# A change to a kernel

A Trainium2 kernel in raw Bass. Each change is traced through the code before it is run; then its result is given, and at the end why.

## The inputs

The reference program's inputs, by name, type and shape:

~~~text
x: float32 [8, 256, 512]
cond_2048: float32 [8, 512]
L0_cond_Wq: float32 [256, 256]
L0_cond_Wk: float32 [256, 256]
L0_cond_Wv: float32 [256, 256]
L0_cond_b: float32 [1]
L0_ffn_gate_W_packed: int32 [4096, 256]
L0_ffn_gate_scales: float32 [4096, 16]
L0_ffn_up_W_packed: int32 [4096, 256]
L0_ffn_up_scales: float32 [4096, 16]
L0_ffn_down_W_packed: int32 [512, 2048]
L0_ffn_down_scales: float32 [512, 128]
~~~

## The kernel

This version passes the check below. Parts that the changes do not touch are left out, as marked.

~~~python
from contextlib import ExitStack
import concourse.bass as bass
from concourse import mybir
P = 128
B, C, T = 8, 256, 512
F = 4096
NHEAD, DH = 16, 16
CK = C // P
TT = T // P
BLOCK = 32
QUADS = NHEAD // 4
UNIT_HEADS = P // DH
SEED_ROW = 64
MAX_ROW = 96
STACK_ROWS = 98
SEED_Q = 1024.0
MASK_K = 32768.0
MAX_K = 16.0
SCORE_SCALE = DH ** -0.5
Y_SCALE = 64.0
W_SCALE = 64.0
I_SCALE = 64.0
CODE_SCALE = 2.0 ** 14
GROUPS = 4
# ... lines 25 to 31 stand in the diff
    ALU, ACT, AX = mybir.AluOpType, mybir.ActivationFunctionType, mybir.AxisListType
    ctx = ExitStack()
    with ctx:
        def sb(name, shape, dt):
            return ctx.enter_context(nc.sbuf_tensor(name, shape, dt))
        def ps(name, shape, dt):
            return ctx.enter_context(nc.psum_tensor(name, shape, dt))
        def sem(name):
            return ctx.enter_context(nc.semaphore(name))
        y_hi = sb("y_hi", [P, TT, B * C], f16)
        y_lo = sb("y_lo", [P, TT, B * C], f16)
        w_even = [sb("w_even_hi", [P, UNITS, 2, WORDS], f16), sb("w_even_lo", [P, UNITS, 2, WORDS], f16)]
        dq_packed = sb("dq_packed", [P, WORDS], u32)
        dq_scales = sb("dq_scales", [P, WORDS], f32)
        dq_code = sb("dq_code", [P, WORDS], u32)
        dq_sign = sb("dq_sign", [P, WORDS], u32)
        dq_mag = sb("dq_mag", [P, WORDS], u32)
        dq_w = sb("dq_w", [P, 2, WORDS], f32)
        big = sb("big", [P, 8192], f32)
        p_exp = big[:, :].rearrange("p (a h k q) -> p a h k q", a=2, h=4, k=2)
        acc = big[:, :].rearrange("p (r h) -> p r h", h=T)
        wide = sb("wide", [P, 2 * UNITS * 2 * WORDS], f16)
        half = UNITS * 2 * WORDS
        w_odd = [wide[:, i * half:(i + 1) * half].rearrange("p (u e w) -> p u e w", u=UNITS, e=2) for i in range(2)]
        stack = NHEAD * T
        q_stack = wide[:, 0:stack].rearrange("p (h q) -> p h q", q=T)
        k_stack = wide[:, stack:2 * stack].rearrange("p (h q) -> p h q", q=T)
        v_words = TT * NHEAD * 32
        v_rows = wide[:, 2 * stack:2 * stack + 2 * v_words].bitcast(f32).rearrange(
            "p (k h d) -> p k h d", k=TT, h=NHEAD)
        parts = wide[:, 2 * stack + 2 * v_words:].rearrange("p (u n q) -> p u n q", u=2, q=T)
        qk = [[[parts[:, u, 2 * s + i, :] for i in range(2)] for u in range(2)] for s in range(2)]
        weights = [w_even, w_odd]
        small = sb("small", [P, 2560], f32)
        x_in = small[:, 0:1024].rearrange("p (k t) -> p k t", k=CK)
        w_proj = [small[:, 1024 + i * 512:1024 + (i + 1) * 512].rearrange("p (k o) -> p k o", k=CK) for i in range(3)]
        gelu = small[:, 0:1024].rearrange("p (i t) -> p i t", i=2)
        inter = small[:, 1024:2048].rearrange("p (i t) -> p i t", i=2)
# ... lines 70 to 76 stand in the diff
        any_now = sb("any_now", [P, 1], f32)
        in_hi = sb("in_hi", [P, 2, T], f16)
        in_lo = sb("in_lo", [P, 2, T], f16)
        mask_all = big[:, 0:B * T]
        mask_b = big[0:B, 4096:4608]
        mask_s = big[0:B, 4608:5120]
        any_b = big[0:B, 5120:5121]
        bias_b = big[0:B, 5121:5122]
        bias_s = big[0:B, 5122:5123]
        bias_hi = big[0:B, 5124:5125].bitcast(f16)[:, 0:1]
        bias_lo = big[0:B, 5125:5126]
        seed = big[0:B, 5632:5632 + 768].bitcast(f16).rearrange("b (r t) -> b r t", r=3)
        seed_dram = nc.dram_tensor("seed_rows", [B, 3, T], f16, kind="Internal").ap()
        qk_dram = nc.dram_tensor("qk_parts", [2, 4, P, T], f16, kind="Internal").ap()
        psum = ps("psum", [P, 8, 512], f32)
        p_score, p_max, p_av, p_misc = psum[:, 0:4, :], psum[:, 4:6, :], psum[:, 6, :], psum[:, 7, :]
        p_gate, p_up, p_out = [psum[:, 0, :], psum[:, 2, :]], [psum[:, 1, :], psum[:, 3, :]], psum[:, 4:8, :]
        consts_in = sem("consts_in")
        ident_in = sem("ident_in")
        setup = sem("setup")
# ... lines 97 to 100 left out
        qk_proj = sem("qk_proj")
        qk_hi = sem("qk_hi")
        qk_lo = sem("qk_lo")
        v_proj = sem("v_proj")
        v_ready = sem("v_ready")
        qk_out = [sem("qk_out0"), sem("qk_out1")]
        stack_in = [sem("stack_in0"), sem("stack_in1")]
        max_mm = sem("max_mm")
        max_red = sem("max_red")
        max_t = sem("max_t")
        max_hi_s = sem("max_hi_s")
        max_lo_s = sem("max_lo_s")
        max_in = sem("max_in")
        score_mm = sem("score_mm")
        exp_done = sem("exp_done")
        av_done = sem("av_done")
        av_out = sem("av_out")
        y_t = sem("y_t")
        y_rec_s = sem("y_rec_s")
        y_norm = sem("y_norm")
        y_hi_s = sem("y_hi_s")
# ... lines 122 to 127 stand in the diff
        gate_mm = sem("gate_mm")
        up_mm = sem("up_mm")
        gelu_s = sem("gelu_s")
        inter_s = sem("inter_s")
        in_hi_s = sem("in_hi_s")
        in_lo_s = sem("in_lo_s")
        down_mm = sem("down_mm")
        sum_mm = sem("sum_mm")
        acc_add = sem("acc_add")
        stored = sem("stored")
# ... lines 138 to 162 stand in the diff
                    body(0, 0)
                with eng.Fori(1 if g == 0 else 0, CHUNKS) as t:
                    body(g, t)
        def wait_apart(eng, spare, sem, value):
            eng.wait_ge(sem, value)
            eng.reg_mov(spare, 0)
        def unit_of(w, u):
            return w[:, u] if isinstance(u, int) else w[:, bass.ds(u, 1)].rearrange("p u e w -> p (u e) w")
# ... lines 171 to 178 stand in the diff
            sp.wait_ge(qk_lo, 4 * b + 2 * u + 2)
            sp.dma_start(qk_dram[u].rearrange("n p q -> p n q"), parts[:, u]).then_inc(qk_out[u], 16)
        def fill_stack(sp, b, u, first):
            sp.wait_ge(qk_out[u], 16 * b + 16)
            if not first:
                sp.wait_ge(score_mm, 32 * (b - 1) + 16 * u + 16)
            heads = slice(u * UNIT_HEADS, (u + 1) * UNIT_HEADS)
            for side, (dst, order) in enumerate(((q_stack, (0, 0, 1, 1)), (k_stack, (0, 1, 0, 1)))):
                for j, i in enumerate(order):
                    sp.dma_start(dst[j * DH:(j + 1) * DH, heads, :],
                                 qk_dram[u, 2 * side + i].rearrange("(h r) q -> r h q", r=DH)).then_inc(stack_in[u], 16)
            sp.dma_start(k_stack[SEED_ROW:SEED_ROW + 3, heads, :],
                         seed_dram[b].unsqueeze(1).broadcast_to([3, UNIT_HEADS, T])).then_inc(stack_in[u], 16)
        def move_max(sp, b, g):
            sp.wait_ge(max_lo_s, 4 * b + g + 1)
# ... lines 194 to 212 stand in the diff
                dve.wait_ge(dq_step, done + 1)
                nc.vector.tensor_scalar(dq_sign[:, :], dq_code[:, :], 12, 0x80008000, ALU.logical_shift_left,
                                        ALU.bitwise_and).then_inc(dq_step, 1)
            elif k == 2:
                nc.vector.tensor_scalar(dq_mag[:, :], dq_code[:, :], 9, 0x0E000E00, ALU.logical_shift_left,
                                        ALU.bitwise_and).then_inc(dq_step, 1)
            elif k == 3:
# ... lines 220 to 233 stand in the diff
                sp.dma_start(w_proj[i], w.rearrange("(k p) o -> p k o", p=P)).then_inc(consts_in, 16)
            load_x(sp, 0)
            sp.dma_start(mask_all, mask.rearrange("b t -> (b t)").partition_broadcast(P)).then_inc(consts_in, 16)
            sp.dma_start(mask_b, mask).then_inc(consts_in, 16)
            sp.dma_start(bias_b, bias.partition_broadcast(B)).then_inc(consts_in, 16)
            load_unit(sp, 0, 0)
            sp.wait_ge(setup, 8)
            sp.dma_start(seed_dram, seed).then_inc(seed_out, 16)
            sp.wait_ge(seed_out, 16)
            store_qk(sp, 0, 0)
            store_qk(sp, 0, 1)
            fill_stack(sp, 0, 0, True)
# ... lines 246 to 263 stand in the diff
            for r in range(CHUNKS):
                sp.dma_start(acc[:, 4 * r:4 * r + 4, :],
                             x.rearrange("b (k p) t -> p (b k) t", p=P)[:, 4 * r:4 * r + 4, :]).then_inc(acc_in, 16)
            with sp.Fori(UNITS + 1, GROUPS * UNITS) as n:
                load_unit(sp, n, n)
            for t in range(CHUNKS):
                sp.wait_ge(acc_add, 4 * ((GROUPS - 1) * CHUNKS + t + 1))
                sp.dma_start(out[t * 512:(t + 1) * 512, :].rearrange("(r p) h -> p r h", p=P),
                             acc[:, 4 * t:4 * t + 4, :]).then_inc(stored, 16)
            sp.wait_ge(stored, 16 * CHUNKS)
        @block.gpsimd
        def _(pool):
            nc.gpsimd.memset(ident[:, :], 0.0).then_inc(ident_in, 1)
            pool.wait_ge(ident_in, 1)
            nc.gpsimd.affine_select(out=ident[:, :], in_=ident[:, :], compare_op=ALU.not_equal, fill=1.0, base=0,
                                    pattern=[[-1, P]], channel_multiplier=1).then_inc(ident_in, 1)
            def split_y(b, g):
                q = 4 * b + g
                cols = bass.ds(b * C + g * 64, 64)
                wait_apart(pool, pool_spare, y_norm, q + 1)
                nc.gpsimd.tensor_copy(y_hi[:, :, cols], y_f[:, :, :]).then_inc(y_hi_s, 1)
                wait_apart(pool, pool_spare, y_hi_s, q + 1)
                nc.gpsimd.tensor_tensor(y_lo[:, :, cols], y_f[:, :, :], y_hi[:, :, cols],
                                        ALU.subtract).then_inc(y_lo_s, 1)
            def body(b, first, last):
                if not first:
# ... lines 290 to 301 stand in the diff
            def qk_part(b, side, u, first):
                n = 4 * b + 2 * u + side
                if not first:
                    act.wait_ge(qk_out[u], 16 * b)
                    if side == 0 and u == 0:
                        act.wait_ge(any_set, b + 1)
                act.wait_ge(qk_proj, n + 1)
                scale = 1.0 if side else any_now[:, :]
                nc.scalar.activation(qk[side][u][0], p_misc, ACT.Copy, scale=scale).then_inc(qk_hi, 1)
            def v_part(b, u, first):
                act.wait_ge(v_proj, 2 * b + u + 1)
                if not first:
                    act.wait_ge(av_done, 8 * (b - 1) + 4 * u + 4)
                nc.scalar.activation(v_rows[:, :, u * UNIT_HEADS:(u + 1) * UNIT_HEADS, 0:DH],
                                     p_misc.rearrange("p (k h d) -> p k h d", k=TT, h=UNIT_HEADS),
                                     ACT.Copy).then_inc(v_ready, 1)
            def max_part(b, g, first):
                q = 4 * b + g
                act.wait_ge(max_t, q + 1)
                if not (first and g == 0):
                    act.wait_ge(max_in, 32 * q)
                nc.scalar.activation(max_rows[0][:, :], p_misc[0:16, 0:P], ACT.Copy,
                                     scale=-1.0 / MAX_K).then_inc(max_hi_s, 1)
            act.wait_ge(setup, 8)
            act.wait_ge(any_set, 1)
            qk_part(0, 0, 0, True)
            qk_part(0, 1, 0, True)
            qk_part(0, 0, 1, True)
            qk_part(0, 1, 1, True)
            v_part(0, 0, True)
            max_part(0, 0, True)
# ... lines 333 to 384 stand in the diff
            chunks(act, chunk)
        @block.vector
        def _(dve):
            nc.vector.memset(q_stack[SEED_ROW:MAX_ROW, :, :], SEED_Q).then_inc(setup, 1)
            nc.vector.memset(k_stack[SEED_ROW:MAX_ROW, :, :], 0.0).then_inc(setup, 1)
            nc.vector.memset(k_stack[MAX_ROW:STACK_ROWS, :, :], MAX_K).then_inc(setup, 1)
            nc.vector.memset(v_rows[:, :, :, :], 0.0).then_inc(setup, 1)
            dve.wait_ge(setup, 4)
            nc.vector.memset(v_rows[:, :, :, DH:DH + 1], 1.0 / Y_SCALE).then_inc(setup, 1)
            dve.wait_ge(consts_in, 96)
            nc.vector.reduce_max(any_key[:, :], mask_all.rearrange("p (b t) -> p b t", b=B), AX.X).then_inc(setup, 1)
            nc.vector.reduce_max(any_b, mask_b, AX.X).then_inc(dve_own, 1)
            nc.vector.tensor_scalar(mask_s, mask_b, 1.0, MASK_K, ALU.subtract, ALU.mult).then_inc(dve_own, 1)
            nc.vector.tensor_scalar(bias_s, bias_b, 1.0 / (SCORE_SCALE * SEED_Q), None, ALU.mult).then_inc(dve_own, 1)
            dve.wait_ge(dve_own, 3)
            nc.vector.tensor_scalar(seed[:, 0, :], mask_s, any_b, None, ALU.mult).then_inc(dve_own, 1)
            nc.vector.tensor_scalar(bias_s, bias_s, any_b, None, ALU.mult).then_inc(dve_own, 1)
            dve.wait_ge(dve_own, 5)
            nc.vector.tensor_copy(bias_hi, bias_s).then_inc(dve_own, 1)
            dve.wait_ge(dve_own, 6)
            nc.vector.tensor_tensor(bias_lo, bias_s, bias_hi, ALU.subtract).then_inc(dve_own, 1)
            nc.vector.tensor_scalar(mask_s, mask_b, 0.0, None, ALU.mult).then_inc(dve_own, 1)
            dve.wait_ge(dve_own, 8)
            nc.vector.tensor_scalar(seed[:, 1, :], mask_s, bias_hi, None, ALU.add).then_inc(setup, 1)
            nc.vector.tensor_scalar(seed[:, 2, :], mask_s, bias_lo, None, ALU.add).then_inc(setup, 1)
            def qk_part(b, side, u):
                n = 4 * b + 2 * u + side
                dve.wait_ge(qk_hi, n + 1)
# ... lines 413 to 476 stand in the diff
                    dve.wait_ge(in_hi_s, s + 1)
# ... lines 478 to 484 stand in the diff
                    dve.wait_ge(sum_mm, 4 * c + r + 1)
# ... lines 486 to 547 stand in the diff
                    last = nc.tensor.transpose(p_misc[:, t * P:(t + 1) * P], av_sb[:, t * P:(t + 1) * P], ident[:, :])
                last.then_inc(y_t, 1)
            pe.wait_ge(consts_in, 96)
            pe.wait_ge(ident_in, 2)
            pe.wait_ge(setup, 8)
# ... lines 553 to 605 stand in the diff
            def three_products(dst, w, cols, i, t):
                rows = bass.ds(t * 512, 512)
                for j in range(2):
                    for e in range(2):
                        k = 2 * j + e
                        c = slice(cols + j * P, cols + (j + 1) * P)
                        nc.tensor.matmul(dst, w[0][:, i, e, c], y_hi[:, k, rows], start=(k == 0), stop=False)
                        nc.tensor.matmul(dst, w[0][:, i, e, c], y_lo[:, k, rows], start=False, stop=False)
                        last = nc.tensor.matmul(dst, w[1][:, i, e, c], y_hi[:, k, rows], start=False, stop=(k == 3))
                return last
            def down(g, t, i, w):
                s = (g * CHUNKS + t) * UNITS + i
                pe.wait_ge(in_lo_s, s + 1)
                e, u = i % 2, i - i % 2
# ... lines 620 to 627 stand in the diff
                    last = nc.tensor.matmul(dst, in_lo[:, i % 2, rows], w_hi, start=False, stop=(i == UNITS - 1))
                    if i == UNITS - 1:
                        last.then_inc(sum_mm, 1)
                if i < UNITS - 1:
                    last.then_inc(down_mm, 1)
            def chunk(g, t):
                w = weights[g % 2]
# ... lines 635 to 645 stand in the diff
                down(g, t, UNITS - 1, w)
            chunks(pe, chunk)
def by_parity(a, axis):
    shape = a.shape
    a = a.reshape(*shape[:axis], shape[axis] // 256, 128, 2, *shape[axis + 1:])
    return a.swapaxes(axis + 1, axis + 2).reshape(shape)
def kernel(**inputs):
    import concourse.bacc as bacc
    import numpy as np
    from concourse.bass_utils import run_bass_kernel_spmd
    given = {k: np.asarray(v) for k, v in inputs.items()}
    def ffn_units(gate, up, down):
        r = gate.shape[0] // 2
        g, u = (a.reshape(2, r, F // P, P).transpose(2, 1, 0, 3).reshape(F // P, r, 2 * P) for a in (gate, up))
        d = down.reshape(F // 256, r, 2, 256).transpose(0, 2, 1, 3).reshape(F // P, r, 256)
        return np.ascontiguousarray(np.concatenate([g, u, d], axis=2))
    gate_w, up_w = (by_parity(given[f"L0_ffn_{n}_W_packed"], 0).T for n in ("gate", "up"))
    gate_s, up_s = (by_parity(given[f"L0_ffn_{n}_scales"], 0).T for n in ("gate", "up"))
    down_w, down_s = (by_parity(given[f"L0_ffn_down_{n}"], 0).T for n in ("W_packed", "scales"))
# ... lines 665 to 678 left out
    out = nc.dram_tensor("out", (B * C, T), mybir.dt.float32, kind="ExternalOutput").ap()
    build(nc, out=out, **args)
    r = run_bass_kernel_spmd(nc, [arrays], core_ids=[0])
    got = r.results[0]["out"].reshape(B, C, T // 256, 2, 128)
    return np.ascontiguousarray(got.swapaxes(3, 4)).reshape(B, C, T)
~~~

## The check

Each version is built for the chip and then run in the instruction-level simulator with its race detector on. The run must end, and the outputs must be finite and agree with the reference within bounds. A version can fail by a data race, a semaphore race, a deadlock, NaN or inf, wrong values, a read of memory that it has not written, or a refusal by the build. The simulator fills memory that was never written with NaN and refuses most reads of bytes that still belong to an earlier tile.

## Change 1, to the kernel above

~~~diff
--- before.py
+++ after.py
@@ -25,7 +25,7 @@
 UNITS = F // P // GROUPS
 CHUNKS = B * C // 512
 WORDS = 2 * P + 2 * P + 256
-DQ_STEPS = 5
+DQ_STEPS = 4
 STACK_DMAS = 9
 def build(nc, x, mask, bias, wq, wk, wv, packed, scales, out):
     f32, f16, u32 = mybir.dt.float32, mybir.dt.float16, mybir.dt.uint32
@@ -70,7 +70,7 @@
         av_sb = sb("av_sb", [P, T], f32)
         y_f = sb("y_f", [P, TT, 64], f32)
         y_rec = sb("y_rec", [P, TT, 4], f32)
-        maxima = sb("maxima", [P, 16], f32)
+        maxima = sb("maxima", [P, 2, 16], f32)
         max_rows = [sb("max_hi", [16, P], f16), sb("max_lo", [16, P], f16)]
         ident = sb("ident", [P, P], f32)
         any_key = sb("any_key", [P, B], f32)
@@ -122,6 +122,8 @@
         y_lo_s = sem("y_lo_s")
         dq_in = sem("dq_in")
         dq_step = sem("dq_step")
+        scaled = sem("scaled")
+        w_f_s = sem("w_f_s")
         w_hi_s = sem("w_hi_s")
         w_lo_s = sem("w_lo_s")
         acc_in = sem("acc_in")
@@ -138,25 +140,38 @@
         act_spare = nc.scalar.alloc_register("act_spare")
         pool_spare = nc.gpsimd.alloc_register("pool_spare")
         block = ctx.enter_context(nc.Block())
-        PLAN = [
-            ["S0a", "M3", "AVb", "S1a", "M3", "S2a", "M3", "Y", "S3a", "M3", "S0b", "M2", "AVa", "S1b", "M2",
-             *extra, "S2b", "MT", *late, "S3b"]
-            for extra, late in ((["V1"], []), ([], ["Q0", "K0"]), ([], []), (["Q1"], ["K1", "V0"]))
-        ]
+        PLAN = ("S0a m A2 m S1a m A3 AO m S2a m x0 m x1 xH1 S3a m xL1 m Y m S0b YN x2 m A0 x3 xH3 m S1b xL3 A1 MT m "
+                "S2b MH m ML x4 S3b m x5 xH5 m m").split()
+        AHEAD = PLAN[PLAN.index("MT"):].count("m")
+        WORK = [{5: "V1"}, {1: "Q0", 3: "K0"}, {1: "Q1", 3: "K1"}, {5: "V0"}]
         def plan(g, first, last):
-            for step in PLAN[g]:
-                if first and g == 0 and step in ("AVb", "Y"):
+            tile = AHEAD
+            for step in PLAN:
+                if step in ("A2", "A3", "AO", "Y", "YN") and first and g == 0:
                     continue
-                if last and (step in ("Q0", "K0", "Q1", "K1", "V0") or (g == 3 and (step[0] == "M"))):
-                    continue
-                yield step
+                if step == "m" or step[0] == "M":
+                    ahead = 2 if step == "m" and tile >= 16 else 1
+                    at = tile % 16
+                    tile += step == "m"
+                    if not (last and g + ahead > 3):
+                        yield step, (ahead, at)
+                elif step[0] == "x":
+                    piece = int(step[-1])
+                    work = WORK[g].get(piece | 1)
+                    if work and not (last and work != "V1"):
+                        yield step[:-1], (work, piece & 1)
+                else:
+                    yield step, None
+        def of_batch(b, g):
+            return (b, g) if g < 4 else (b + 1, g - 4)
         def batches(eng, body):
             body(0, True, False)
             with eng.Fori(1, B - 1) as b:
                 body(b, False, False)
             body(B - 1, False, True)
-        def first_steps(s, count):
-            return isinstance(s, int) and s < count
+        def wait_from(eng, sem, value):
+            if not isinstance(value, int) or value > 0:
+                eng.wait_ge(sem, value)
         def chunks(eng, body):
             for g in range(GROUPS):
                 if g == 0:
@@ -171,8 +186,7 @@
         def load_x(sp, b):
             sp.dma_start(x_in, x[b].rearrange("(k p) t -> p k t", p=P)).then_inc(x_loaded, 16)
         def load_unit(sp, n, count):
-            if not (isinstance(count, int) and count == 0):
-                sp.wait_ge(dq_step, DQ_STEPS * count)
+            wait_from(sp, w_f_s, count)
             sp.dma_start(dq_packed[:, :], packed[n]).then_inc(dq_in, 16)
             sp.dma_start(dq_scales[:, :], scales[n].unsqueeze(1).broadcast_to([8, 16, WORDS])).then_inc(dq_in, 16)
         def store_qk(sp, b, u):
@@ -194,19 +208,29 @@
             for i in range(2):
                 sp.dma_start(q_stack[MAX_ROW + i:MAX_ROW + i + 1, 4 * g:4 * g + 4, :].rearrange(
                     "o h (t q) -> o (h t) q", q=P), max_rows[i][:, :]).then_inc(max_in, 16)
+        def weight_f(pool, n):
+            pool.wait_ge(dq_step, DQ_STEPS * n + DQ_STEPS)
+            pool.wait_ge(scaled, n + 1)
+            wait_from(pool, w_lo_s, n)
+            nc.gpsimd.tensor_tensor(dq_w[:, :, :], dq_code[:, :].bitcast(f16).rearrange("p (w e) -> p e w", e=2),
+                                    dq_scales[:, :].unsqueeze(1).broadcast_to([P, 2, WORDS]),
+                                    ALU.mult).then_inc(w_f_s, 1)
+        def weight_scale(act, n):
+            act.wait_ge(dq_in, 32 * n + 32)
+            nc.scalar.activation(dq_scales[:, :], dq_scales[:, :], ACT.Copy,
+                                 scale=CODE_SCALE * W_SCALE).then_inc(scaled, 1)
         def weight_lo(pool, n, w, u):
             wait_apart(pool, pool_spare, w_hi_s, n + 1)
             nc.gpsimd.tensor_tensor(unit_of(w[1], u), dq_w[:, :, :], unit_of(w[0], u),
                                     ALU.subtract).then_inc(w_lo_s, 1)
         def weight_hi(act, n, w, u):
-            wait_apart(act, act_spare, dq_step, DQ_STEPS * n + DQ_STEPS)
+            wait_apart(act, act_spare, w_f_s, n + 1)
             nc.scalar.copy(unit_of(w[0], u), dq_w[:, :, :]).then_inc(w_hi_s, 1)
         def decode(dve, n, k):
             done = DQ_STEPS * n
             if k == 0:
                 dve.wait_ge(dq_in, 32 * n + 32)
-                if not (isinstance(n, int) and n == 0):
-                    dve.wait_ge(dq_step, done)
+                wait_from(dve, w_f_s, n)
                 nc.vector.scalar_tensor_tensor(out=dq_code[:, :], in0=dq_packed[:, :], scalar=12, in1=dq_packed[:, :],
                                                op0=ALU.logical_shift_left, op1=ALU.bitwise_or).then_inc(dq_step, 1)
             elif k == 1:
@@ -220,14 +244,6 @@
                 dve.wait_ge(dq_step, done + 3)
                 nc.vector.tensor_tensor(dq_code[:, :], dq_sign[:, :], dq_mag[:, :],
                                         ALU.bitwise_or).then_inc(dq_step, 1)
-            else:
-                dve.wait_ge(dq_step, done + 4)
-                if not (isinstance(n, int) and n == 0):
-                    dve.wait_ge(w_lo_s, n)
-                nc.vector.scalar_tensor_tensor(
-                    out=dq_w[:, :, :], in0=dq_code[:, :].bitcast(f16).rearrange("p (w e) -> p e w", e=2),
-                    scalar=CODE_SCALE * W_SCALE, in1=dq_scales[:, :].unsqueeze(1).broadcast_to([P, 2, WORDS]),
-                    op0=ALU.mult, op1=ALU.mult).then_inc(dq_step, 1)
         @block.sync
         def _(sp):
             for i, w in enumerate((wq, wk, wv)):
@@ -246,18 +262,18 @@
             move_max(sp, 0, 0)
             def body(b, first, last):
                 fill_stack(sp, b, 1, first)
+                move_max(sp, b, 1)
                 if not last:
                     sp.wait_ge(v_proj, 2 * b + 2)
                     load_x(sp, b + 1)
-                move_max(sp, b, 1)
+                    store_qk(sp, b + 1, 0)
                 move_max(sp, b, 2)
                 if not last:
-                    store_qk(sp, b + 1, 0)
                     fill_stack(sp, b + 1, 0, False)
+                    store_qk(sp, b + 1, 1)
                 move_max(sp, b, 3)
                 load_unit(sp, b + 1, b + 1)
                 if not last:
-                    store_qk(sp, b + 1, 1)
                     move_max(sp, b + 1, 0)
             batches(sp, body)
             sp.wait_ge(av_done, 8 * B)
@@ -290,12 +306,16 @@
                     split_y(b - 1, 3)
                 for g in range(3):
                     split_y(b, g)
-                weight_lo(pool, b, weights[0], b)
+                    if g == 1:
+                        weight_f(pool, b)
+                    if g == 2:
+                        weight_lo(pool, b, weights[0], b)
             batches(pool, body)
             split_y(B - 1, 3)
             for g in range(GROUPS - 1):
                 with pool.Fori(0, CHUNKS) as t:
                     for i in range(2):
+                        weight_f(pool, (g + 1) * UNITS + 2 * t + i)
                         weight_lo(pool, (g + 1) * UNITS + 2 * t + i, weights[(g + 1) % 2], 2 * t + i)
         @block.scalar
         def _(act):
@@ -333,52 +353,51 @@
             def body(b, first, last):
                 for g in range(QUADS):
                     q = 4 * b + g
-                    for step in plan(g, first, last):
+                    for step, arg in plan(g, first, last):
                         if step[0] == "S":
                             h, a = int(step[1]), "ab".index(step[2])
-                            n = 8 * q + 4 * a + h
-                            act.wait_ge(score_mm, n + 1)
-                            if not (first and g == 0):
-                                act.wait_ge(av_done, 2 * q - 1 + a)
+                            act.wait_ge(score_mm, 8 * q + 4 * a + h + 1)
+                            wait_from(act, av_done, 2 * q - 1 + a)
                             nc.scalar.activation(p_exp[:, a, h], p_score[:, 2 * (h % 2):2 * (h % 2) + 2, :], ACT.Exp,
                                                  scale=SCORE_SCALE).then_inc(exp_done, 1)
-                        elif step == "AVb":
-                            copy_av(q - 1, first and g == 1)
-                        elif step == "MT":
-                            nb, ng = (b, g + 1) if g < 3 else (b + 1, 0)
-                            max_part(nb, ng, False)
-                        elif step == "V1":
-                            v_part(b, 1, first)
-                        elif step == "V0":
-                            v_part(b + 1, 0, False)
-                        elif step in ("Q0", "K0", "Q1", "K1"):
-                            qk_part(b + 1, "QK".index(step[0]), int(step[1]), False)
-                weight_hi(act, b, weights[0], b)
-            def copy_av(q, first):
+                        elif step == "AO":
+                            copy_av(q - 1)
+                        elif step == "MH":
+                            max_part(*of_batch(b, g + 1), False)
+                        elif step == "xH":
+                            work = arg[0]
+                            if work[0] == "V":
+                                v_part(b if work == "V1" else b + 1, int(work[1]), first and work == "V1")
+                            else:
+                                qk_part(b + 1, "QK".index(work[0]), int(work[1]), False)
+                    if g == 0:
+                        weight_scale(act, b)
+                    if g == 2:
+                        weight_hi(act, b, weights[0], b)
+            def copy_av(q):
                 act.wait_ge(av_done, 2 * q + 2)
-                if not first:
-                    act.wait_ge(y_t, q)
+                wait_from(act, y_t, q)
                 nc.scalar.copy(av_sb[:, :], p_av).then_inc(av_out, 1)
             batches(act, body)
-            copy_av(4 * B - 1, False)
+            copy_av(4 * B - 1)
             def chunk(g, t):
                 for i in range(UNITS):
                     s = (g * CHUNKS + t) * UNITS + i
                     act.wait_ge(gate_mm, s + 1)
-                    if not first_steps(s, 2):
-                        act.wait_ge(inter_s, s - 1)
+                    wait_from(act, inter_s, s - 1)
                     nc.scalar.activation(gelu[:, i % 2, :], p_gate[i % 2], ACT.Gelu_apprx_tanh,
                                          scale=1.0 / (Y_SCALE * W_SCALE)).then_inc(gelu_s, 1)
                     act.wait_ge(inter_s, s + 1)
                     c = g * CHUNKS + t
                     if i >= 2:
                         act.wait_ge(down_mm, (UNITS - 1) * c + i - 1)
-                    elif not first_steps(s, 2):
-                        if i == 0:
-                            act.wait_ge(down_mm, (UNITS - 1) * c)
-                        else:
-                            act.wait_ge(sum_mm, 4 * c)
+                    elif i == 0:
+                        wait_from(act, down_mm, (UNITS - 1) * c)
+                    else:
+                        wait_from(act, sum_mm, 4 * c)
                     nc.scalar.copy(in_hi[:, i % 2, :], inter[:, i % 2, :]).then_inc(in_hi_s, 1)
+                    if g < GROUPS - 1 and i % 4 == 0:
+                        weight_scale(act, (g + 1) * UNITS + 2 * t + i // 4)
                     if g < GROUPS - 1 and i % 4 == 3:
                         u = 2 * t + i // 4
                         weight_hi(act, (g + 1) * UNITS + u, weights[(g + 1) % 2], u)
@@ -413,64 +432,57 @@
                 scale = 1.0 if side else any_now[:, :]
                 nc.vector.scalar_tensor_tensor(out=qk[side][u][1], in0=p_misc, scalar=scale, in1=qk[side][u][0],
                                                op0=ALU.mult, op1=ALU.subtract).then_inc(qk_lo, 1)
-            def reduce_maxima(b, g, n0, count, first):
+            def reduce_maximum(b, g, n):
                 q = 4 * b + g
-                if n0 == 0 and not first:
-                    dve.wait_ge(max_t, q)
-                for n in range(n0, n0 + count):
-                    dve.wait_ge(max_mm, 16 * q + n + 1)
-                    nc.vector.reduce_max(maxima[:, n:n + 1], p_max[:, n % 2, :], AX.X).then_inc(max_red, 1)
+                if n == 0:
+                    wait_from(dve, max_t, q - 1)
+                dve.wait_ge(max_mm, 16 * q + n + 1)
+                nc.vector.reduce_max(maxima[:, g % 2, n:n + 1], p_max[:, n % 2, :], AX.X).then_inc(max_red, 1)
             def max_part(b, g):
                 q = 4 * b + g
                 dve.wait_ge(max_hi_s, q + 1)
                 nc.vector.scalar_tensor_tensor(out=max_rows[1][:, :], in0=p_misc[0:16, 0:P], scalar=-1.0 / MAX_K,
                                                in1=max_rows[0][:, :], op0=ALU.mult,
                                                op1=ALU.subtract).then_inc(max_lo_s, 1)
-            def normalise(q, first):
-                rows = p_misc.rearrange("p (k h d) -> p k h d", k=TT, h=4)
+            def normalise(q):
                 dve.wait_ge(y_t, q + 1)
-                nc.vector.reciprocal(y_rec[:, :, :], rows[:, :, :, DH]).then_inc(y_rec_s, 1)
+                nc.vector.reciprocal(y_rec[:, :, :], y_rows[:, :, :, DH]).then_inc(y_rec_s, 1)
                 dve.wait_ge(y_rec_s, q + 1)
-                if not first:
-                    dve.wait_ge(y_lo_s, q)
-                nc.vector.tensor_tensor(y_f[:, :, :].rearrange("p k (h d) -> p k h d", h=4), rows[:, :, :, 0:DH],
+                wait_from(dve, y_lo_s, q)
+                nc.vector.tensor_tensor(y_f[:, :, :].rearrange("p k (h d) -> p k h d", h=4), y_rows[:, :, :, 0:DH],
                                         y_rec[:, :, :].unsqueeze(3).broadcast_to([P, TT, 4, DH]),
                                         ALU.mult).then_inc(y_norm, 1)
             dve.wait_ge(setup, 8)
             nc.vector.tensor_copy(any_now[:, :], any_key[:, 0:1]).then_inc(any_set, 1)
+            y_rows = p_misc.rearrange("p (k h d) -> p k h d", k=TT, h=4)
             for side, u in ((0, 0), (1, 0), (0, 1), (1, 1)):
                 qk_part(0, side, u)
-            reduce_maxima(0, 0, 0, 16, True)
+            for n in range(16 + AHEAD):
+                reduce_maximum(0, n // 16, n % 16)
             max_part(0, 0)
             def body(b, first, last):
                 if not last:
                     nc.vector.tensor_copy(any_now[:, :], any_key[:, bass.ds(b + 1, 1)]).then_inc(any_set, 1)
                 for g in range(QUADS):
-                    q = 4 * b + g
-                    nb, ng = (b, g + 1) if g < 3 else (b + 1, 0)
-                    n = 0
-                    for step in plan(g, first, last):
-                        if step in ("M2", "M3"):
-                            count = int(step[1])
-                            reduce_maxima(nb, ng, n, count, False)
-                            n += count
-                        elif step == "MT":
-                            max_part(nb, ng)
-                        elif step == "Y":
-                            normalise(q - 1, first and g == 1)
-                        elif step in ("Q0", "K0", "Q1", "K1"):
-                            qk_part(b + 1, "QK".index(step[0]), int(step[1]))
-                    for k in ((0, 1, 2), (3,), (4,), ())[g]:
+                    for step, arg in plan(g, first, last):
+                        if step == "m":
+                            reduce_maximum(*of_batch(b, g + arg[0]), arg[1])
+                        elif step == "ML":
+                            max_part(*of_batch(b, g + 1))
+                        elif step == "YN":
+                            normalise(4 * b + g - 1)
+                        elif step == "xL":
+                            qk_part(b + 1, "QK".index(arg[0][0]), int(arg[0][1]))
+                    for k in ((0, 1), (2, 3), (), ())[g]:
                         decode(dve, b, k)
             batches(dve, body)
-            normalise(4 * B - 1, False)
+            normalise(4 * B - 1)
             def chunk(g, t):
                 for i in range(UNITS):
                     s = (g * CHUNKS + t) * UNITS + i
                     dve.wait_ge(gelu_s, s + 1)
                     dve.wait_ge(up_mm, s + 1)
-                    if not first_steps(s, 2):
-                        dve.wait_ge(in_lo_s, s - 1)
+                    wait_from(dve, in_lo_s, s - 1)
                     nc.vector.scalar_tensor_tensor(out=inter[:, i % 2, :], in0=p_up[i % 2],
                                                    scalar=I_SCALE / (Y_SCALE * W_SCALE), in1=gelu[:, i % 2, :],
                                                    op0=ALU.mult, op1=ALU.mult).then_inc(inter_s, 1)
@@ -478,7 +490,7 @@
                     nc.vector.tensor_tensor(in_lo[:, i % 2, :], inter[:, i % 2, :], in_hi[:, i % 2, :],
                                             ALU.subtract).then_inc(in_lo_s, 1)
                     if g < GROUPS - 1:
-                        for k in ((0,), (1, 2), (3, 4), ())[i % 4]:
+                        for k in ((0,), (1, 2), (3,), ())[i % 4]:
                             decode(dve, (g + 1) * UNITS + 2 * t + i // 4, k)
                 c = g * CHUNKS + t
                 for r in range(4):
@@ -486,62 +498,59 @@
                     if g == 0:
                         dve.wait_ge(acc_in, 16 * CHUNKS)
                     rows = acc[:, bass.ds(4 * t + r, 1), :].rearrange("p r h -> p (r h)")
-                    if not first_steps(c, 1) and g > 0:
+                    if g > 0:
                         dve.wait_ge(acc_add, 4 * (c - CHUNKS) + r + 1)
                     nc.vector.scalar_tensor_tensor(out=rows, in0=p_out[:, r, :], scalar=1.0 / (I_SCALE * W_SCALE),
                                                    in1=rows, op0=ALU.mult, op1=ALU.add).then_inc(acc_add, 1)
             chunks(dve, chunk)
         @block.tensor
         def _(pe):
-            def project_qk(b, side, u):
-                if side == 0 and u == 0:
+            def project_qk(b, side, u, k):
+                if side == 0 and u == 0 and k == 0:
                     pe.wait_ge(x_loaded, 16 * b + 16)
-                for k in range(CK):
-                    last = nc.tensor.matmul(p_misc, w_proj[side][:, k, u * P:(u + 1) * P], x_in[:, k, :],
-                                            start=(k == 0), stop=(k == CK - 1))
-                last.then_inc(qk_proj, 1)
-            def project_v(b, u):
-                for t in range(TT):
+                last = nc.tensor.matmul(p_misc, w_proj[side][:, k, u * P:(u + 1) * P], x_in[:, k, :],
+                                        start=(k == 0), stop=(k == CK - 1))
+                if k == CK - 1:
+                    last.then_inc(qk_proj, 1)
+            def project_v(b, u, i):
+                for t in (2 * i, 2 * i + 1):
                     for k in range(CK):
                         last = nc.tensor.matmul(p_misc[:, t * P:(t + 1) * P], x_in[:, k, t * P:(t + 1) * P],
                                                 w_proj[2][:, k, u * P:(u + 1) * P], start=(k == 0), stop=(k == CK - 1))
-                last.then_inc(v_proj, 1)
-            def max_tiles(b, g, n0, count, first):
-                q = 4 * b + g
-                if n0 == 0:
+                if i == 1:
+                    last.then_inc(v_proj, 1)
+            def max_tile(b, g, n):
+                if n == 0:
                     pe.wait_ge(stack_in[g // 2], 16 * STACK_DMAS * b + 16 * STACK_DMAS)
-                for n in range(n0, n0 + count):
-                    if not (first and n < 2):
-                        pe.wait_ge(max_red, 16 * q + n - 1)
-                    h, t = 4 * g + n // 4, n % 4
-                    nc.tensor.matmul(p_max[:, n % 2, :], q_stack[0:MAX_ROW, h, t * P:(t + 1) * P],
-                                     k_stack[0:MAX_ROW, h, :], start=True, stop=True).then_inc(max_mm, 1)
+                wait_from(pe, max_red, 16 * (4 * b + g) + n - 1)
+                h, t = 4 * g + n // 4, n % 4
+                nc.tensor.matmul(p_max[:, n % 2, :], q_stack[0:MAX_ROW, h, t * P:(t + 1) * P],
+                                 k_stack[0:MAX_ROW, h, :], start=True, stop=True).then_inc(max_mm, 1)
             def transpose_maxima(b, g):
                 pe.wait_ge(max_red, 16 * (4 * b + g) + 16)
-                nc.tensor.transpose(p_misc[0:16, 0:P], maxima[:, :], ident[:, :]).then_inc(max_t, 1)
-            def scores(b, g, h, a, first):
+                nc.tensor.transpose(p_misc[0:16, 0:P], maxima[:, g % 2, :], ident[:, :]).then_inc(max_t, 1)
+            def scores(b, g, h, a):
                 n = 8 * (4 * b + g) + 4 * a + h
                 if h == 0 and a == 0:
                     pe.wait_ge(max_in, 32 * (4 * b + g) + 32)
-                if not (first and g == 0 and a == 0 and h < 2):
-                    pe.wait_ge(exp_done, n - 1)
+                wait_from(pe, exp_done, n - 1)
                 for j in range(2):
                     k = 2 * a + j
                     last = nc.tensor.matmul(p_score[:, 2 * (h % 2) + j, :], k_stack[0:STACK_ROWS, 4 * g + h, k * P:(k + 1) * P],
                                             q_stack[0:STACK_ROWS, 4 * g + h, :], start=True, stop=True)
                 last.then_inc(score_mm, 1)
-            def product_v(b, g, a, first):
-                q = 4 * b + g
-                pe.wait_ge(exp_done, 8 * q + 4 * a + 4)
-                if a == 0:
+            def product_v(b, g, k):
+                q, a, j = 4 * b + g, k // 2, k % 2
+                if j == 0:
+                    pe.wait_ge(exp_done, 8 * q + 4 * a + 4)
+                if k == 0:
                     pe.wait_ge(v_ready, 2 * b + g // 2 + 1)
-                    if not first:
-                        pe.wait_ge(av_out, q)
-                for j in range(2):
-                    for h in range(4):
-                        last = nc.tensor.matmul(p_av[32 * h:32 * h + 32, :], v_rows[:, 2 * a + j, 4 * g + h, :],
-                                                p_exp[:, a, h, j, :], start=(a == 0 and j == 0), stop=(a == 1 and j == 1))
-                last.then_inc(av_done, 1)
+                    wait_from(pe, av_out, q)
+                for h in range(4):
+                    last = nc.tensor.matmul(p_av[32 * h:32 * h + 32, :], v_rows[:, k, 4 * g + h, :],
+                                            p_exp[:, a, h, j, :], start=(k == 0), stop=(k == TT - 1))
+                if j == 1:
+                    last.then_inc(av_done, 1)
             def transpose_y(q):
                 pe.wait_ge(av_out, q + 1)
                 for t in range(TT):
@@ -553,53 +562,57 @@
             for side, u in ((0, 0), (1, 0), (0, 1), (1, 1)):
                 if side or u:
                     pe.wait_ge(qk_lo, 2 * u + side)
-                project_qk(0, side, u)
+                for k in range(CK):
+                    project_qk(0, side, u, k)
             pe.wait_ge(qk_lo, 4)
-            project_v(0, 0)
-            max_tiles(0, 0, 0, 16, True)
+            for i in range(2):
+                project_v(0, 0, i)
+            for n in range(16):
+                max_tile(0, 0, n)
             pe.wait_ge(v_ready, 1)
             transpose_maxima(0, 0)
+            for n in range(AHEAD):
+                max_tile(0, 1, n)
             def body(b, first, last):
                 misc = (max_lo_s, 4 * b + 1)
                 for g in range(QUADS):
                     q = 4 * b + g
-                    nb, ng = (b, g + 1) if g < 3 else (b + 1, 0)
-                    n = 0
-                    for step in plan(g, first, last):
+                    for step, arg in plan(g, first, last):
                         if step[0] == "S":
-                            scores(b, g, int(step[1]), "ab".index(step[2]), first)
-                        elif step in ("M2", "M3"):
-                            count = int(step[1])
-                            max_tiles(nb, ng, n, count, False)
-                            n += count
-                        elif step == "AVb":
-                            pb, pg = (b, g - 1) if g else (b - 1, 3)
-                            product_v(pb, pg, 1, False)
-                        elif step == "AVa":
-                            product_v(b, g, 0, first and g == 0)
+                            scores(b, g, int(step[1]), "ab".index(step[2]))
+                        elif step == "m":
+                            max_tile(*of_batch(b, g + arg[0]), arg[1])
+                        elif step in ("A2", "A3"):
+                            product_v(*((b, g - 1) if g else (b - 1, 3)), int(step[1]))
+                        elif step in ("A0", "A1"):
+                            product_v(b, g, int(step[1]))
                         elif step == "Y":
                             pe.wait_ge(*misc)
                             transpose_y(q - 1)
                             misc = (y_norm, q)
                         elif step == "MT":
                             pe.wait_ge(*misc)
-                            transpose_maxima(nb, ng)
-                            misc = (max_lo_s, 4 * nb + ng + 1)
-                        elif step == "V1":
-                            pe.wait_ge(*misc)
-                            project_v(b, 1)
-                            misc = (v_ready, 2 * b + 2)
-                        elif step == "V0":
-                            pe.wait_ge(*misc)
-                            project_v(b + 1, 0)
-                            misc = (v_ready, 2 * b + 3)
-                        else:
-                            side, u = "QK".index(step[0]), int(step[1])
-                            pe.wait_ge(*misc)
-                            project_qk(b + 1, side, u)
-                            misc = (qk_lo, 4 * (b + 1) + 2 * u + side + 1)
+                            transpose_maxima(*of_batch(b, g + 1))
+                            misc = (max_lo_s, q + 2)
+                        elif step == "x":
+                            work, piece = arg
+                            u = int(work[1])
+                            if piece == 0:
+                                pe.wait_ge(*misc)
+                            if work == "V1":
+                                project_v(b, 1, piece)
+                                misc = (v_ready, 2 * b + 2)
+                            elif work == "V0":
+                                project_v(b + 1, 0, piece)
+                                misc = (v_ready, 2 * b + 3)
+                            else:
+                                side = "QK".index(work[0])
+                                project_qk(b + 1, side, u, piece)
+                                misc = (qk_lo, 4 * (b + 1) + 2 * u + side + 1)
+                return misc
             batches(pe, body)
-            product_v(B - 1, 3, 1, False)
+            product_v(B - 1, 3, 2)
+            product_v(B - 1, 3, 3)
             pe.wait_ge(y_norm, 4 * B - 1)
             transpose_y(4 * B - 1)
             pe.wait_ge(y_lo_s, 4 * B)
@@ -620,8 +633,8 @@
                 w_hi, w_lo = (w[p][:, u:u + 2, e, 4 * P:4 * P + 256] for p in range(2))
                 for r in range(4):
                     dst = p_out[:, r, :]
-                    if i == 0 and not first_steps(s, 1):
-                        pe.wait_ge(acc_add, 4 * (g * CHUNKS + t) - 3 + r)
+                    if i == 0:
+                        wait_from(pe, acc_add, 4 * (g * CHUNKS + t) - 3 + r)
                     rows = slice(r * P, (r + 1) * P)
                     nc.tensor.matmul(dst, in_hi[:, i % 2, rows], w_hi, start=(i == 0), stop=False)
                     nc.tensor.matmul(dst, in_hi[:, i % 2, rows], w_lo, start=False, stop=False)
@@ -635,11 +648,9 @@
                 pe.wait_ge(w_lo_s, UNITS * (g + 1))
                 for i in range(UNITS):
                     s = (g * CHUNKS + t) * UNITS + i
-                    if not first_steps(s, 2):
-                        pe.wait_ge(gelu_s, s - 1)
+                    wait_from(pe, gelu_s, s - 1)
                     three_products(p_gate[i % 2], w, 0, i, t).then_inc(gate_mm, 1)
-                    if not first_steps(s, 2):
-                        pe.wait_ge(inter_s, s - 1)
+                    wait_from(pe, inter_s, s - 1)
                     three_products(p_up[i % 2], w, 2 * P, i, t).then_inc(up_mm, 1)
                     if i:
                         down(g, t, i - 1, w)
~~~

### Trace

1. Hunks in diff order.
   - DQ_STEPS goes from 5 to 4.
   - `maxima` becomes [P, 2, 16].
   - Semaphores `scaled` and `w_f_s` are added.
   - One PLAN string with AHEAD, WORK, `of_batch` and `wait_from` replaces the four lists.
   - `load_unit` waits on `w_f_s`.
   - `weight_f` (Pool) and `weight_scale` (ACT) are added, and decode step 4 is removed.
   - SP moves are reordered in `body`.
   - Pool, ACT, DVE and PE bodies are rewritten: finer pieces over PSUM banks 4-5 (`p_max`), 6 (`p_av`) and 7 (`p_misc`).
   - FFN waits are rewritten with `wait_from`.

2. PLAN arithmetic. Counting `m` tokens gives 11 before MT and 5 after it, so AHEAD = 5 and the total is 16. In one g, `tile` runs 5..15 for group g+1, is 16 at MT, then gives at = 0..4 for group g+2. The prologue does 16 tiles of (0,0) and 5 of (0,1), so group 1 resumes at tile 5. In the last batch g=2 keeps ahead 1 and drops ahead 2, and g=3 drops everything. The tile order is therefore consecutive on PE and DVE.

3. Do bank reuse and `maxima` reuse hold? PE tile n waits `max_red, 16 * (4 * b + g) + n - 1`. For n=0 that covers tile 14 of the previous group, the last user of bank 4; for n=1 it covers tile 15. DVE at n=0 waits `max_t, q - 1`, meaning transposes 0..q-2 are done, and q-2 is the previous owner of that half. MT waits `max_red` 16Q+16 for its group Q, and later reductions go to the other half. Both reuses are ordered.

4. Does `wait_from` drop a needed wait? It skips only integers ≤ 0. Scores n=0,1 give -1 and 0; exp at q=0 gives -1 and 0; `av_out` at q=0 gives 0; `acc_add` at c=0 gives r-3 ≤ 0; `gelu_s` gives s-1 ≤ 0 for s=0,1. Each skipped target is true from the start. Loop values are expressions and always wait.

5. `p_misc` chain. Within a g the order is x0/x1, Y, x2/x3, MT, x4/x5, each first piece waiting `misc`. Q0 at g=1 waits `v_ready` 2b+2; Y waits `qk_lo`; K0 waits `y_norm`; MT waits `qk_lo`; V0 waits `max_lo_s` q+2. The two pieces of a product are separated only by work in other banks, so start on k=0 and accumulation on k=1 survive.

   Is V0 lost at the batch boundary? `batches` ignores `return misc`, and the next body starts from `misc = (max_lo_s, 4 * b + 1)`, not from `v_ready`. The next bank-7 writer is Y in g=0, through `pe.wait_ge(av_out, q + 1)` inside `transpose_y`. That increment comes from AO, which ACT issues after the `v_part` of xH5 and after later exps. The Trainium skill's PSUM page calls the ScalarE queue strict FIFO, and the increment fires on completion of the AO copy behind `v_part`. The read is over before Y writes.

6. `p_av` and `p_exp`. k=0 waits `exp_done` 8q+4, `v_ready` and `av_out` q; k=2 waits `exp_done` 8q+8; increments at k=1 and k=3 give `av_done` 2q+1 and 2q+2. Exp a=0 waits 2q-1 (k=0,1 of q-1 finished reading half 0); a=1 waits 2q. AO waits 2q for group q-1. Counts match. `v_part(b+1, 0)` waits 8b+4, reached by group 1's k=3 at g=2, before V0 at g=3. `v_part(b, 1)` waits 8b, reached at A3 of g=0, before x5.

7. SP order, a middle b. `fill_stack(b,1)` precedes g=0's first tile of (b,2), which needs `stack_in[1]`. `move_max(b,1)` follows MT of g=0. The V1 wait precedes `load_x`, needed by Q0 in g=1. `store_qk(b+1,0)` needs K0's low part, produced in g=1 before that g's MT. `move_max(b,2)` then releases g=2's scores. `fill_stack(b+1,0)` waits `score_mm` 32b+16, all scores of g=0 and 1, and feeds the (b+1,0) tile after MT in g=2. `store_qk(b+1,1)` needs K1 before MT in g=2, and `move_max(b,3)` follows. No wait points forward in a cycle.

   Can the earlier store overwrite `qk_dram[1]` while `fill_stack(b,1)` still reads it? PE waited for all nine `stack_in[1]` DMAs at tile (b,2,0) in g=0, and Q1 of b+1 is issued after that in g=2; `qk_lo` 4b+8 therefore orders the store. For u=0 the same chain runs through the tile (b,0,0) wait. Rows 96-97 for group 2 of b+1 are written after `score_mm` 32b+32 was awaited.

8. Dequantisation bytes. Removing step 4 took its waits on `dq_step` done+4 and `w_lo_s` n; `weight_f` has `DQ_STEPS * n + DQ_STEPS`, `scaled` n+1 and `w_lo_s` n. `dq_code` is rewritten at k=0 only after `w_f_s` n. `dq_scales` is scaled in place after `dq_in` 32n+32 and reloaded after `w_f_s`. `dq_packed` reload also follows `w_f_s`, which implies decode finished. `weight_hi` waits `w_f_s` n+1 and `weight_lo` waits `w_hi_s`.
   The value is code × (scale × 2^20), an exact power-of-two regrouping. Operands are SBUF f16 and f32 on Pool, with a stride and a broadcast on the free axis; no PSUM is touched.

9. Does ACT hang at the end of g=2? It waits `w_f_s` b+1. Pool reaches `weight_f(b)` after `split_y(b,1)`, which needs `y_norm` 4b+2 from YN in g=2; its `y_t` needs AO, which ACT issued early in g=2. Decode ended after g=1 and scaling after g=0. `weight_lo(b)` follows `split_y(b,2)`, and `normalise(4b+3)` needs only that split. No cycle appears.

10. FFN. n=8 is loaded by SP's last body after `w_f_s` 8. In chunk 0, ACT scales at i=0 and 4; DVE decodes at i=0,1,2 then 4,5,6; ACT takes the high part at i=3 and 7. Unit 9's load needs `w_f_s` 9, already awaited by `weight_hi(8)` at i=3. The last unit is 31 at g=2, t=3, i=4. Writes to `w_odd` over the stacks come after `gate_mm`, behind the PE wait `y_lo_s` 4B.

11. `any_now` for b+1 is written at the start of body b; its last reader for b, DVE's Q1 low part, had waited for ACT's `qk_hi`, PE waits for its `qk_lo` before the next `p_misc` write, and DVE waits for a later `max_mm` before it overwrites `any_now`. `maxima` grows by 64 bytes a partition.

12. No fault was found. The riskiest new access is the regrouped `p_misc` hand-over with the discarded `misc` at the batch boundary, closed by `pe.wait_ge(av_out, q + 1)` behind ACT's FIFO. Next is the earlier `fill_stack(b+1,0)`, closed by `sp.wait_ge(score_mm, 32 * (b - 1) + 16 * u + 16)`. The forecast is a pass.

Verdict before the run: it passes the check (chance of passing: 85 in 100).

### Result

The version passed the check.

## Why change 1 passed

A near version deadlocked:

~~~text
DeadlockException: Deadlock detected!
simulate(): machine quiescent with 59 timeline(s) still parked — deadlock:
  core 0 I-1872: parked on SemWait { wait: SyncWait { sync_type: semaphore, id: 116, ant_name: Some("max_mm"), wait_mode: sem_ge_imm, wait_value: Some(34), wait_reg: None }, receive_overhead_ns: 7 }
  core 0 I-297: parked on SemWait { wait: SyncWait { sync_type: semaphore, id: 128, ant_name: Some("y_norm"), wait_mode: sem_ge_imm, wait_value: Some(1), wait_reg: None }, receive_overhead_ns: 35 }
[cut]
~~~

From that version to this one:

~~~diff
--- before.py
+++ after.py
@@ -142,5 +142,5 @@
         block = ctx.enter_context(nc.Block())
         PLAN = ("S0a m A2 m S1a m A3 AO m S2a m x0 m x1 xH1 S3a m xL1 m Y m S0b YN x2 m A0 x3 xH3 m S1b xL3 A1 MT m "
-                "S2b MH x4 m ML S3b m x5 xH5 m m").split()
+                "S2b MH m ML x4 S3b m x5 xH5 m m").split()
         AHEAD = PLAN[PLAN.index("MT"):].count("m")
         WORK = [{5: "V1"}, {1: "Q0", 3: "K0"}, {1: "Q1", 3: "K1"}, {5: "V0"}]
~~~

The order that could most easily deadlock is the tail of PLAN, "S2b MH m ML x4". PE, ACT and DVE each walk this one list in order. At `x4`, PE waits `misc`, which MT has set to `(max_lo_s, q + 2)`; DVE supplies that increment at `ML`. Any `m` that DVE meets before `ML` must therefore also come before `x4` on PE.

The near version had "MH x4 m ML". In group 0 of batch 0 the work at `x4` is V1. By MT 16 + 5 + 11 = 32 tiles have been issued, and the `m` right after MT is the 33rd. PE then stopped at `x4` for `max_lo_s` 2. DVE, at the next `m`, waited for tile 34 through `dve.wait_ge(max_mm, 16 * q + n + 1)`, which is 32 + 1 + 1 with q = 2 and n = 1. That tile stood behind PE's wait, and `ML` stood behind DVE's.

The message prints `max_mm` at 34, likely DVE's wait. `y_norm` at 1 is likely Pool's first split, a consequence. PE's own parked line is cut.

Here PE issues tile 34 before `x4`. Its `max_red` wait is for 32, already reached, so DVE passes to `ML`. The rule comes from the code, each engine's program order, and the message confirms it. A chip run is not run.

The trace in hindsight. The outcome was right, but the trace never closed the decisive risk. Step 5 lists the `misc` waits, among them "V0 waits `max_lo_s` q+2", and step 2 counts the 16 tiles; neither compares DVE's `m` before `ML` with PE's `x4`. Step 9 tests a cycle only at the end of g=2, through ACT and Pool, and step 12 ranks the batch-boundary hand-over of `p_misc` as riskiest.

Recounted: 11 + 5 = 16 tiles, 9 stack DMAs, `qk_lo` 4b+8, scale 2^20, last unit 31.

The pass settles in the simulator that the hand-over of step 5 and the early refill of step 7 complete without a reported race. It says nothing about a chip.

To carry over. When several engines walk one shared step list, check for each cross-engine wait that everything the signalling engine must finish before its increment depends only on steps the waiting engine has issued before that wait; moving one token past another can close a cycle.
